# A change to a kernel

A Trainium2 kernel in raw Bass for eight cores. Each change is traced through the code before it is run; then its result is given, and at the end why.

## The inputs

From the reference program:

~~~python
kernel_name = 'mk_prb_d1_jaxref_4096_8fb84b'
def setup_inputs(seed: int = 0):
    np.random.seed(seed)
    _w = jnp.asarray
    def _L0_attn_setup():
        import jax, jax.numpy as jnp
        import numpy as np
        EMB = 4096
        HEADS = 32
        SCALE = 4
        D = EMB // HEADS
        HKV = HEADS // SCALE
        B, S = (2, 2048)
        key = jax.random.key(seed)
        ks = jax.random.split(key, 7)
        std = 0.02
        return {'x': jax.random.normal(ks[0], (B, S, EMB), jnp.float32), 'Wq': jax.random.normal(ks[1], (EMB, D, HEADS), jnp.float32) * std, 'bq': jnp.zeros((D, HEADS), jnp.float32), 'Wk': jax.random.normal(ks[2], (EMB, D, HKV), jnp.float32) * std, 'bk': jnp.zeros((D, HKV), jnp.float32), 'Wv': jax.random.normal(ks[3], (EMB, D, HKV), jnp.float32) * std, 'bv': jnp.zeros((D, HKV), jnp.float32)}
    _L0_attn_in = _L0_attn_setup()
    def _L0_ffn_setup():
        import jax, jax.numpy as jnp
        import numpy as np
        SCALING = 32.0 / 16.0
        def _dequantize(qweight, scales, zeros):
            high = (qweight >> 4).astype(jnp.float32)
            low = (qweight & 15).astype(jnp.float32)
            O, half = qweight.shape
            w = jnp.stack([high, low], axis=-1).reshape(O, half * 2)
            return w * scales.astype(jnp.float32)[:, None] + zeros.astype(jnp.float32)[:, None]
        key = jax.random.key(seed)
        ks = jax.random.split(key, 6)
        B, S, IN, OUT, R = (4, 2048, 4096, 4096, 16)
        x = jax.random.normal(ks[0], (B, S, IN), dtype=jnp.float32)
        qweight = jax.random.randint(ks[1], (OUT, IN // 2), 0, 256, dtype=jnp.int32)
        scales = (jax.random.uniform(ks[2], (OUT,), dtype=jnp.float32) * 0.01 + 0.0001).astype(jnp.float16)
        zeros = (jax.random.normal(ks[3], (OUT,), dtype=jnp.float32) * 0.05).astype(jnp.float16)
        lora_A = jax.random.normal(ks[4], (R, IN), dtype=jnp.float32) * (1.0 / np.sqrt(IN))
        lora_B = jax.random.normal(ks[5], (OUT, R), dtype=jnp.float32) * 0.01
        return {'x': x, 'qweight': qweight, 'scales': scales, 'zeros': zeros, 'lora_A': lora_A, 'lora_B': lora_B}
    _L0_ffn_in = _L0_ffn_setup()
    _d = {
        "L0_attn_x": _L0_attn_in["x"],
        "L0_attn_Wq": _L0_attn_in["Wq"],
        "L0_attn_bq": _L0_attn_in["bq"],
        "L0_attn_Wk": _L0_attn_in["Wk"],
        "L0_attn_bk": _L0_attn_in["bk"],
        "L0_attn_Wv": _L0_attn_in["Wv"],
        "L0_attn_bv": _L0_attn_in["bv"],
        "L0_ffn_qweight": _L0_ffn_in["qweight"],
        "L0_ffn_scales": _L0_ffn_in["scales"],
        "L0_ffn_zeros": _L0_ffn_in["zeros"],
        "L0_ffn_lora_A": _L0_ffn_in["lora_A"],
        "L0_ffn_lora_B": _L0_ffn_in["lora_B"],
    }
    _x0 = _d["L0_attn_x"]
    _d["L0_attn_x"] = jax.random.normal(jax.random.fold_in(jax.random.key(seed), 1), (1, 16384, 4096), dtype=_x0.dtype)
    del _x0
    return _d
~~~

## The kernel

This version passes the check below. Parts that the changes do not touch are left out, as marked.

~~~python
import numpy as np
import ml_dtypes
from contextlib import ExitStack
import concourse.bass as bass
import concourse.mybir as mybir
import concourse.bass_utils as _bu
from concourse.bass_utils import run_bass_kernel_spmd
if not getattr(_bu, "_ldw_patched", False):
    _orig_run_command = _bu.run_command
    def _run_command_ldw(cmd, *a, **kw):
        try:
            cmd = ["--enable-ldw-opt=true" if c == "--enable-ldw-opt=false" else c
# ... lines 13 to 22 left out
I32 = mybir.dt.int32
U8 = mybir.dt.uint8
# ... lines 25 to 29 left out
TOKC = 2048
MT = TOKC // 128
KT = 32
FNB = 8
NU = FNB * MT
NG = TOKC // 16
NH = 2 * NG
INVSQ = 0.08838834764831845
EPS = 1e-5
XS = 512.0
# ... lines 40 to 47 stand in the diff
    q, r = divmod(s - off, period)
    return q if r == 0 and 0 <= q < n else None
def phased(s, phase, period=HP):
    return s + (S0 + phase - s) % period
def unit_end(u):
# ... lines 53 to 98 stand in the diff
    _add.append(_a)
    FIX_LOAD[_load[-1]] = _u
    FIX_ADD[_add[-1]] = _u
ADDS = []
for _u in range(NU):
    ADDS.append((ADDS[-1] if ADDS else 0) + (2 if direct(_u) else 1))
def build_program():
    nc = bass.Bass("TRN2", target_bir_lowering=False)
    xin = nc.dram_tensor("xin", [TOKC, 4096], F32, kind="ExternalInput").ap()
    wq = nc.dram_tensor("wq", [8192, 2048], F32, kind="ExternalInput").ap()
    wk = nc.dram_tensor("wk", [256, 16384], F32, kind="ExternalInput").ap()
    wv = nc.dram_tensor("wv", [256, 16384], F32, kind="ExternalInput").ap()
    qt = nc.dram_tensor("qt", [8192, 1024], I32, kind="ExternalInput").ap()
    aaug = nc.dram_tensor("aaug", [128, 544], F32, kind="ExternalInput").ap()
    lorabt = nc.dram_tensor("lorabt", [16, 4096], F32, kind="ExternalInput").ap()
    bqin = nc.dram_tensor("bqin", [1, 4096], F32, kind="ExternalInput").ap()
    bkin = nc.dram_tensor("bkin", [1, 1024], F32, kind="ExternalInput").ap()
    bvin = nc.dram_tensor("bvin", [128, 8], F32, kind="ExternalInput").ap()
    scin = nc.dram_tensor("scin", [1, 4096], F16, kind="ExternalInput").ap()
    zrin = nc.dram_tensor("zrin", [1, 4096], F16, kind="ExternalInput").ap()
    identin = nc.dram_tensor("identin", [128, 128], BF16, kind="ExternalInput").ap()
    maskin = nc.dram_tensor("maskin", [128, 4], BF16, kind="ExternalInput").ap()
    selin = nc.dram_tensor("selin", [128, 512], BF16, kind="ExternalInput").ap()
    lscin = nc.dram_tensor("lscin", [17, 1], F32, kind="ExternalInput").ap()
    out_h = nc.dram_tensor("out", [TOKC, 4096], F32, kind="ExternalOutput").ap()
# ... lines 124 to 130 stand in the diff
        psum = lambda *a: ctx.enter_context(nc.psum_tensor(*a))
        XB = 16512
        TB = XB + 131072
        def sb(name, shape, dtype, off):
# ... lines 135 to 141 stand in the diff
        xt0 = sb("xt0", [128, 4096], F32, TB + 32768)
        xt1 = sb("xt1", [128, 4096], F32, TB + 49152)
        xns = sb("xns", [128, 4096], BF16, TB + 65536)
        scl = sb("scl", [128, 512], F16, TB + 73728)
# ... lines 146 to 153 stand in the diff
        kst = sb("kst", [128, 2, 4, 128], BF16, TB)
        qst = sb("qst", [128, 2, 4, 128], BF16, TB + 2048)
        vt = sb("vt", [128, 2, 9, 128], BF16, TB + 4096)
# ... lines 157 to 161 left out
        ods = sb("ods", [128, 9, 128], F32, TB + 17920)
        og = sb("og", [128, 1024], BF16, TB + 22528)
        ffw = sb("ffw", [128, 3, 4, 2048], U8, TB + 24576)
        raw = sb("raw", [128, 2, 1024], I32, TB + 49152)
# ... lines 166 to 170 left out
        l1b = sb("l1b", [128, TOKC], BF16, TB + 75776)
# ... lines 172 to 189 left out
        sems = []
        def sem(name):
# ... lines 192 to 200 stand in the diff
        s_bzl = sem("bzl")
        s_yl = [sem(f"yl{i}") for i in range(4)]
# ... lines 203 to 206 left out
        s_xn = sem("xn")
        s_tp = sem("tp")
        s_tv = sem("tv")
        s_ta = sem("ta")
        s_wl = [sem(f"wl{i}") for i in range(6)]
        s_wr = sem("wr")
        s_dm = sem("dm")
        s_kq = sem("kq")
        s_ve = sem("ve")
        s_sg = [sem("sg0"), sem("sg1")]
# ... lines 217 to 220 left out
        s_abf = sem("abf")
        s_ones = sem("ones")
# ... lines 223 to 229 stand in the diff
        s_sc = [sem("sc0"), sem("sc1")]
        s_bz = [sem("bz0"), sem("bz1")]
# ... lines 232 to 236 left out
        s_add = sem("add")
# ... lines 238 to 240 left out
        s_v = [sem("v0"), sem("v1")]
# ... lines 242 to 253 left out
        s_og = sem("og")
        s_ogs = sem("ogs")
# ... lines 256 to 258 left out
        s_fs = [sem("fs0"), sem("fs1")]
        nc.all_engine_barrier()
# ... lines 261 to 266 stand in the diff
                e.wait_ge(s_wr, 3 * blk_i + part + 1)
            else:
                e.wait_ge(s_dm, 16 * (blk_i + 1))
        def sg_free(e, n):
            if n >= 2:
                e.wait_ge(s_sg[n % 2], 16 * (n // 2))
        def nth(u, n):
            return sum(1 for w in range(MT, u + 1) if w % n == u % n)
# ... lines 275 to 279 left out
        def out_rows(u):
# ... lines 281 to 292 stand in the diff
                    e.wait_ge(s_ws, i - 1)
                e.dma_start(out=wraw[:, i % 2, :],
                            in_=wq[i * 128:(i + 1) * 128, :]).then_inc(s_wa[i % 2], 16)
            def wq_store(q):
                nb, r = divmod(q, 16)
# ... lines 298 to 301 left out
            def wq_next(i):
                if i + 2 < 64:
                    wq_load(i + 2)
                if i % 2 == 1:
                    wq_store(i // 2)
            def raw_load(n):
                if n >= 2:
                    e.wait_ge(s_dq, n - 1)
                e.dma_start(out=raw[:, n % 2, :],
                            in_=qt[n * 128:(n + 1) * 128, :]).then_inc(s_raw[n % 2], 16)
            def y_store(u):
# ... lines 313 to 320 stand in the diff
                for j in range(4):
# ... lines 322 to 360 stand in the diff
            e.wait_ge(s_wst[0], 16 * 16)
            e.wait_ge(s_wst[1], 16 * 16)
# ... lines 363 to 373 stand in the diff
            def kq_load(b):
                if b >= 2:
                    e.wait_ge(s_B, 8 * (b - 1))
                for dst, src in ((kst, kd), (qst, qd)):
                    rows = src[b * 64:(b + 1) * 64, :].rearrange(
                        "(s t) (g d) -> (t g) s d", s=4, g=8)
                    e.dma_start(out=dst[:, b % 2], in_=rows).then_inc(s_kl[b % 2], 16)
# ... lines 381 to 389 stand in the diff
                    stored(e, u - 3)
# ... lines 391 to 396 left out
            for s in range(-LEAD, DENSE + TAIL):
                for u in X_AT.get(s, ()):
                    x_load(u)
                nb = hit(s, -400 - 512, 512, FNB)
                if nb is not None and nb >= 2:
                    if nb >= 3:
                        e.wait_ge(s_t1, 16 * (nb - 1))
                    e.dma_start(out=sc[:, nb % 2, :],
                                in_=scin[:, nb * 512:(nb + 1) * 512].to_broadcast([128, 512])
                                ).then_inc(s_sc[nb % 2], 16)
                if s in RAW_AT:
                    raw_load(RAW_AT[s])
# ... lines 409 to 427 stand in the diff
                        continue
                    nb, m = divmod(u, MT)
                    i = DIRECT.index(u)
                    e.wait_ge(s_ogs, 16 * (m + 1))
# ... lines 432 to 436 left out
                for u in LOW_AT.get(s - 13, ()):
# ... lines 438 to 453 left out
            for i in range(2):
                e.wait_ge(s_fs[i], 16 * ((len(FIXUP) - i + 1) // 2))
        def pe_prog(e):
            def turn(m):
                for q in range(4):
                    e.wait_ge(s_xn, 2 * m + 1 + q // 2)
# ... lines 460 to 465 left out
                    ins.then_inc(s_tp, 1)
# ... lines 467 to 469 left out
            def bank_free(n):
# ... lines 471 to 474 left out
                else:
                    p = n - 4
                    if p < 32:
                        e.wait_ge(s_kq, p + 1)
                    elif p < 64:
                        e.wait_ge(s_ve, p - 31)
                    else:
                        e.wait_ge(s_kq, p - 31)
            def oct_ready(o):
                e.wait_ge(s_wl[o % 6], 16 * (o // 6 + 1))
            e.wait_ge(s_cst, 64)
            def low_rank_0(u):
                e.wait_ge(s_t1, u + 1)
                e.wait_ge(s_l1e, u + 1)
                if u == 0:
                    e.wait_ge(s_bzl, 32)
                e.matmul(bank0(u), l1b[:, u * 128:(u + 1) * 128], bzl,
                         start=True, stop=True, skip_group_check=True).then_inc(s_l2, 1)
            for m in range(MT + 1):
                if m < MT:
                    turn(m)
                if m >= 1:
# ... lines 497 to 499 left out
                    if u == 0:
                        e.wait_ge(s_abf, 16)
# ... lines 502 to 510 left out
                    for c in range(8):
                        if u == 0:
                            e.wait_ge(s_dq, c + 1)
# ... lines 514 to 572 left out
            def dense(s):
# ... lines 574 to 587 left out
                if m == 0 and q == 0:
                    e.wait_ge(s_dq, 8 * nb + c + 1)
                k = 2 * c + q % 2 + 16 * (q // 2)
                hb = 2 * nb - 1 + c // 4
# ... lines 592 to 606 left out
            def scores(H):
# ... lines 608 to 611 left out
                else:
                    e.wait_ge(s_kq, 64)
# ... lines 614 to 641 left out
            def values(H):
                g, hh = divmod(H, 2)
# ... lines 644 to 650 stand in the diff
                        e.wait_ge(s_ones, 1)
                    else:
                        e.wait_ge(s_ev, g)
                for j in (2 * hh, 2 * hh + 1):
                    for i in range(4):
                        t = 4 * j + i
                        ins = e.matmul(pa[32 * i:32 * i + 9, j * 128:(j + 1) * 128],
                                       vt[:, m % 2, :, (g % 8) * 16 + t],
# ... lines 659 to 661 left out
            for s in range(DENSE + TAIL):
                k = hit(s, S0, HP, NH + 2)
# ... lines 664 to 677 left out
        def dve_prog(e):
            def tile_stats(m):
                if m >= 1:
                    e.wait_ge(s_st, 3 * m)
                for j in range(8):
                    if j % 2 == 0:
                        e.wait_ge(s_x[m % 2][j // 2], 16 * (m // 2 + 1))
# ... lines 685 to 689 left out
                if m >= 1:
                    e.wait_ge(s_xn, 2 * m)
# ... lines 692 to 694 left out
                e.tensor_scalar(rstd[:, 1:2], mv[:, 0:1], rstd[:, 0:1], -1.0, ALU.mult,
                                ALU.mult).then_inc(s_rs, 1)
            def tile_evict(m):
                for q in range(2):
                    e.wait_ge(s_tp, 4 * m + q + 1)
                    e.tensor_copy(xnT[:, 8 * q:8 * q + 8, m * 128:(m + 1) * 128],
                                  pt[q].rearrange("p (k t) -> p k t", k=8)).then_inc(s_tv, 1)
# ... lines 702 to 707 stand in the diff
                                ALU.add).then_inc(s_kq, 1)
            def wq_sum1(i):
                e.wait_ge(s_wa[i % 2], 16 * (i // 2 + 1))
                e.tensor_tensor(wraw[:, i % 2, 0:1024], wraw[:, i % 2, 0:1024],
                                wraw[:, i % 2, 1024:2048], ALU.add).then_inc(s_ws1, 1)
            def wq_sum2(i):
# ... lines 714 to 716 left out
                    e.wait_ge(s_wst[q % 2], 16 * (q // 2))
# ... lines 718 to 732 stand in the diff
                elif c < 4:
                    if nb >= 3:
                        e.wait_ge(s_main, 16 * (nb - 1))
                    else:
# ... lines 737 to 747 stand in the diff
                    e.wait_ge(s_lz, 2)
                e.wait_ge(s_l1, m + 1)
                e.tensor_scalar(l1b[0:17, m * 128:(m + 1) * 128], ps[0:17, 1536:1664], lsc[:, 0:1],
                                None, ALU.mult).then_inc(s_l1e, 1)
            def scale_0(u):
# ... lines 753 to 758 left out
                e.tensor_tensor(tl[:, u % 2, :], ps[:, b * 512:(b + 1) * 512], scl,
                                ALU.mult).then_inc(s_t1, 1)
            def add_low_0(u):
                e.wait_ge(s_l2, u + 1)
                e.wait_ge(s_t1, u + 1)
# ... lines 764 to 778 stand in the diff
                if m + 1 < MT:
                    tile_stats(m + 1)
                if 1 <= m <= MT:
# ... lines 782 to 800 stand in the diff
            e.wait_ge(s_zero, 2)
            i = 0
            for mg in range(8):
                for _ in range(3):
# ... lines 805 to 807 left out
                for n in range(4 * mg, 4 * mg + 4):
                    kq_evict(n)
            while i < 52:
# ... lines 811 to 813 left out
            for mg in range(4):
                for _ in range(3):
# ... lines 816 to 818 left out
                for n in range(64 + 4 * mg, 68 + 4 * mg):
# ... lines 820 to 826 stand in the diff
                hh = H % 2
                e.wait_ge(s_A, H + 1)
                dst = mx[:, hh, 64 * hh:64 * hh + 64].rearrange("p (j c) -> p j c", j=2)[:, :, 0:4]
                e.reduce_max(dst, ps[:, hh * 1024:(hh + 1) * 1024].rearrange(
# ... lines 831 to 839 left out
            def scale(u):
                nb, m = divmod(u, MT)
                e.wait_ge(s_main, u + 1)
                if m == 0:
                    e.wait_ge(s_sc[nb % 2], 16 * ((nb - 1) // 2 + 1))
                if u >= MT + 2:
                    e.wait_ge(s_add, ADDS[u - 2] - (1 if direct(u - 2) else 0))
                e.tensor_tensor(tt[:, u % 2, :], pd[u % 3][:, :], sc[:, nb % 2, :],
                                ALU.mult).then_inc(s_t1, 1)
            def add_low(u):
                e.wait_ge(s_l2, u + 1)
                e.wait_ge(s_t1, u + 1)
                e.tensor_tensor(tt[:, u % 2, :], pd[u % 3][:, :], tt[:, u % 2, :],
                                ALU.add).then_inc(s_t2, 1)
# ... lines 854 to 870 stand in the diff
                if H is not None:
                    row_max(H)
# ... lines 873 to 898 stand in the diff
                             scale=1.0 / (XS * XS)).then_inc(s_sq, 1)
                e.wait_ge(s_rs, m + 1)
                if m >= 1:
                    e.wait_ge(s_tp, 4 * m)
                for h in range(2):
                    e.activation(xns[:, h * 2048:(h + 1) * 2048], xt[m % 2][:, h:4096:2],
                                 AF.Identity, bias=rstd[:, 1:2],
                                 scale=rstd[:, 0:1]).then_inc(s_xn, 1)
                for q in range(2, 4):
                    e.wait_ge(s_tp, 4 * m + q + 1)
# ... lines 909 to 914 stand in the diff
                tg, ct = divmod(r, 4)
                h = 4 * vb + ct
                e.wait_ge(s_dm, n + 1)
                sg_free(e, n)
# ... lines 919 to 928 stand in the diff
                if H >= 2:
                    e.wait_ge(s_av, H - 1)
                e.activation(et[:, hh * 1024:(hh + 1) * 1024],
                             ps[:, hh * 1024:(hh + 1) * 1024], AF.Exp,
                             scale=INVSQ / (XS * XS)).then_inc(s_ex, 1)
            def evict_av(g):
# ... lines 935 to 939 left out
                rows = od[g * 16:(g + 1) * 16, :].rearrange(
                    "(j i) (h d) -> i h j d", i=4, h=9)
                for i in range(4):
                    e.dma_start(out=rows[i],
                                in_=avs[32 * i:32 * i + 9, :].rearrange("h (j d) -> h j d", j=4)
                                ).then_inc(s_as, 16)
            for s in range(DENSE + TAIL):
                H = hit(s, S0 + HP + 1, HP, NH)
                if H is not None:
                    exps(H)
                g = hit(s, S0 + 3 * HP + 2, 2 * HP, NG)
                if g is not None:
# ... lines 952 to 973 stand in the diff
                if o < 16:
                    src, nb = (wk, blk_i) if blk_i < 2 else (wv, blk_i - 2)
                else:
                    src, nb = wqs_d, blk_i - 4
                    for i in range(2):
                        e.wait_ge(s_wst[i], 16 * (8 * nb + 2 * part + 2))
# ... lines 980 to 985 stand in the diff
                    stored(e, m - 4)
                e.tensor_copy(xrl[:, m % 4, :], xt[m % 2][:, 0:512]).then_inc(s_cp, 1)
            def add_x_0(u):
                e.wait_ge(s_t2, u + 1)
                e.wait_ge(s_cp, u + 1)
# ... lines 991 to 997 stand in the diff
                if m == MT - 2:
                    e.wait_ge(s_xn, 2 * (MT - 1))
# ... lines 1000 to 1006 left out
                if m >= 2:
# ... lines 1008 to 1019 stand in the diff
                    e.wait_ge(s_l2, 16 * (nb - 1))
                e.dma_start(out=bz[0:16, nb % 2, :],
                            in_=lorabt[:, nb * 512:(nb + 1) * 512]).then_inc(s_bz[nb % 2], 16)
                e.dma_start(out=bz[16:17, nb % 2, :],
                            in_=zrin[:, nb * 512:(nb + 1) * 512]).then_inc(s_bz[nb % 2], 16)
# ... lines 1025 to 1028 left out
            e.memset(vt[:, :, 8, :], 1.0).then_inc(s_ones, 1)
            e.wait_ge(s_cst, 64)
            def diagonal(g, dst, src, prior, prior_n):
# ... lines 1032 to 1035 left out
                e.tensor_tensor(dst, src[:, b % 2, g % 4, :].unsqueeze(1).broadcast_to([128, 4, 128]),
                                mask[:, 0:4].unsqueeze(2).broadcast_to([128, 4, 128]),
                                ALU.mult).then_inc(s_kb, 1)
            def add_x(u):
                nb, m = divmod(u, MT)
                e.wait_ge(s_t2, u + 1)
                e.wait_ge(s_xr[u % 3], 16 * nth(u, 3))
                e.tensor_tensor(xr[:, u % 3, :], xr[:, u % 3, :], tt[:, u % 2, :],
                                ALU.add).then_inc(s_add, 1)
                if direct(u):
# ... lines 1046 to 1049 left out
                    e.tensor_tensor(y, y, ogl[:, i % 2, :].unsqueeze(2).broadcast_to([128, 128, 4]),
                                    ALU.add).then_inc(s_add, 1)
            def add_og(u):
# ... lines 1053 to 1059 stand in the diff
            for s in range(DENSE + TAIL):
                g = hit(s, S0 - HP + 1, 2 * HP, NG)
                if g is not None:
                    diagonal(g, kbd, kst, s_A, 2 * g)
                g = hit(s, S0 + 1, 2 * HP, NG)
                if g is not None:
                    diagonal(g, qbd, qst, s_B, 2 * g)
                for u in LOW_AT.get(s - 7, ()):
# ... lines 1068 to 1070 left out
                nb = hit(s, -300 - 512, 512, FNB)
# ... lines 1072 to 1080 left out
def _host_layouts(Wq, bq, Wk, bk, Wv, bv, qweight, lora_A, lora_B):
# ... lines 1082 to 1099 left out
    return dict(wq=np.ascontiguousarray(wq_t), wk=np.ascontiguousarray(wk_t),
                wv=np.ascontiguousarray(wv_t), bqin=np.ascontiguousarray(bq_p),
                bkin=np.ascontiguousarray(bk_p), bvin=np.ascontiguousarray(bv_p),
                qt=np.ascontiguousarray(qt_t), aaug=np.ascontiguousarray(aaug_t),
                lorabt=np.ascontiguousarray(lora_B.T))
# ... lines 1105 to 1136 left out
~~~

## The check

Each version is built for the chip and then run in the instruction-level simulator with its race detector on. The run must end, and the outputs must be finite and agree with the reference within bounds. A version can fail by a data race, a semaphore race, a deadlock, NaN or inf, wrong values, a read of memory that it has not written, or a refusal by the build. The simulator fills memory that was never written with NaN and refuses most reads of bytes that still belong to an earlier tile. The race detector takes semaphore waits and drains, with what follows from them, as order. Queue order serves between TensorE's matmuls and transposes, except in the row-tile case below; on another engine it does not order a compute instruction's write after an earlier compute instruction's read, whatever the distance. It also counts as data races, when nothing orders them, two engines on one PSUM bank and 32-partition quadrant, reads included; two matmuls from different row tiles of one tiling mode into one bank and quadrant; and two Pool instructions in which different Q7 cores both read or both write the same 16 partitions, the cores being counted from each operand's start partition. A wait on an engine's compute instruction covers its earlier compute instructions. Most reads of SBUF or PSUM bytes last written under another tensor's name are refused, padding included.

## Change 1, to the kernel above

~~~diff
--- before.py
+++ after.py
@@ -40,8 +40,8 @@
 DENSE = (NU - MT) * KT
 S0 = 40
 HP = 13
-AT_MT = 8
-AT_LONG = 10
+AT_MT = 6
+AT_LONG = AT_MT + 1
 LEAD = 96
 TAIL = 160
 def hit(s, off, period, n):
@@ -53,46 +53,75 @@
     return 32 * (u - MT + 1) + (28 if u % MT == MT - 2 else 0)
 def x_slot(u):
     return low_slot(u - 3) + 22 if u >= MT + 3 else -90 + 32 * (u - MT)
+def scale_slot(u):
+    s = unit_end(u) + 1
+    return s if (s - S0) % HP in range(1, AT_MT + 1) else phased(s, 2)
 def low_slot(u):
     if u < MT:
         return -1000
-    ready = unit_end(u) + 6
     if u % MT == MT - 2:
+        ready = scale_slot(u) + 5
         return phased(ready, 0) if ready < S0 + HP * (NH - 1) else unit_end(u) + 18
+    ready = scale_slot(u) + 5
     k = -(-(ready - S0) // (2 * HP)) * 2
     return S0 + HP * max(k, 2) if k <= NH else unit_end(u) + 18
-def dequant_slot(n):
-    nb, c = divmod(n, 8)
-    b = 512 * (nb - 2)
-    if c < 4:
-        return phased(b + 60 + 100 * c, AT_LONG)
-    return phased(b + 457, AT_LONG) + HP * (c - 4)
+def long_slot(p):
+    return S0 + HP * p + AT_LONG
+NPER = DENSE // HP + 12
+STEPS = {}
+_scaled = {(scale_slot(u) - S0) // HP for u in range(MT, NU)
+           if (scale_slot(u) - S0) % HP > 2}
+def _place(step, first, last):
+    free = [p for p in range(first, last) if p not in STEPS]
+    calm = [p for p in free if p not in _scaled]
+    p = (calm or free)[0]
+    STEPS[p] = [step]
+    return p
+for _nb in range(2, FNB):
+    _b = 512 * (_nb - 2)
+    _p = -(-(_b + 458 - S0 - AT_LONG) // HP)
+    for _c in range(4, 8):
+        STEPS[_p + _c - 4] = [("split", 8 * _nb + _c, h) for h in range(2)]
+for _m in range(MT):
+    _p = 16 * _m + 19
+    for _i in range(5):
+        _p = _place(("recip", _m) if _i == 0 else ("out", _m, _i - 1), _p + 1, _p + 12)
+for _nb in range(2, FNB):
+    _b = 512 * (_nb - 2)
+    for _c in range(4):
+        for _h in range(2):
+            _p = -(-(_b + 60 + 96 * _c + 40 * _h - S0 - AT_LONG) // HP)
+            _place(("split", 8 * _nb + _c, _h), _p, _p + 9)
+STEP_AT = {long_slot(p): v for p, v in STEPS.items()}
+OUT_AT = {v[1:]: s for s, l in STEP_AT.items() for v in l if v[0] == "out"}
+RECIP_OF = {s: v[1] for s, l in STEP_AT.items() for v in l if v[0] == "recip"}
+OUT_OF = {s: m for (m, i), s in OUT_AT.items() if i == 3}
+SPLIT_AT = {v[1]: s for s, l in sorted(STEP_AT.items()) for v in l if v[0] == "split"}
 def og_slot(m):
-    return S0 + HP * (16 * m + 20) + AT_LONG
+    return OUT_AT[m, 3]
 def direct(u):
-    return low_slot(u) + 7 > og_slot(u % MT) + 2 * HP + 35
-DEQ_AT = {dequant_slot(n): n for n in range(16, 64)}
-RAW_AT = {dequant_slot(n - 2) + 10: n for n in range(18, 64)}
+    return low_slot(u) + 7 > og_slot(u % MT) + 35
+RAW_AT = {SPLIT_AT[n - 2] + 10: n for n in range(18, 64)}
+SCALE_AT = {scale_slot(u): u for u in range(MT, NU)}
 LOW_AT = {}
 for _u in range(MT, NU):
     LOW_AT.setdefault(low_slot(_u), []).append(_u)
 X_AT = {}
 for _u in range(MT + 1, NU):
     X_AT.setdefault(x_slot(_u), []).append(_u)
-UNIT_AT = {unit_end(u): u for u in range(MT, NU)}
 DIRECT = [u for u in range(NU) if direct(u)]
 FIXUP = [u for m in range(MT) for u in range(m, NU, MT) if not direct(u)]
 FIX_LOAD = {}
 FIX_ADD = {}
 _load, _add = [], []
 for _u in FIXUP:
-    _s = max(og_slot(_u % MT) - 14, low_slot(_u) + 27)
+    _s = max(og_slot(_u % MT) - 2 * HP - 14, low_slot(_u) + 27)
     if _load:
         _s = max(_s, _load[-1] + 3)
     if len(_load) >= 2:
         _s = max(_s, _add[-2] + 9)
     _load.append(_s)
-    _a = max(og_slot(_u % MT) + 2 * HP, _s + 16)
+    _a = max(og_slot(_u % MT), _s + 16)
     if _add:
         _a = max(_a, _add[-1] + 4)
     _a = phased(_a, HP + 7, 2 * HP)
@@ -124,7 +153,8 @@
     wqs_d = nc.dram_tensor("wqs_d", [256, 16384], BF16, kind="Internal").ap()
     qd = nc.dram_tensor("qd", [TOKC, 1024], BF16, kind="Internal").ap()
     kd = nc.dram_tensor("kd", [TOKC, 1024], BF16, kind="Internal").ap()
-    vd = nc.dram_tensor("vd", [2048, 1024], BF16, kind="Internal").ap()
+    vd = nc.dram_tensor("vd", [4096, 512], BF16, kind="Internal").ap()
+    bd = nc.dram_tensor("bd", [1, 2048], BF16, kind="Internal").ap()
     od = nc.dram_tensor("od", [TOKC, 1152], F32, kind="Internal").ap()
     ogd = nc.dram_tensor("ogd", [TOKC, 1024], BF16, kind="Internal").ap()
     with ExitStack() as ctx:
@@ -135,7 +165,11 @@
             return nc.alloc_sbuf_tensor_at(name, shape, dtype, offset=off).ap()
         xnT = sb("xnT", [128, KT, TOKC], BF16, XB)
         ffw0 = sb("ffw0", [128, 2, 4, 2048], U8, TB)
-        rawl = sb("rawl", [128, 4, 1024], I32, TB + 16384)
+        rawl = [sb(f"rawl{i}", [128, 1024], I32, TB + off) for i, off in
+                enumerate((16384, 20480, 8192, 12288, 28672))]
+        bqs = sb("bqs", [1, 4096], F32, TB)
+        bks = sb("bks", [1, 1024], F32, TB + 16384)
+        bsum = sb("bsum", [1, 2048], BF16, TB + 75776)
         abf = sb("abf", [128, KT, 17], BF16, TB + 16384)
         tl = sb("tl", [128, 2, 512], F32, TB + 18432)
         xrl = sb("xrl", [128, 4, 512], F32, TB + 24576)
@@ -146,8 +180,6 @@
         bzl = sb("bzl", [128, 512], BF16, TB + 74752)
         ring = sb("ring", [128, 48, 512], BF16, TB)
         wraw = sb("wraw", [128, 2, 2048], F32, TB + 49152)
-        bqraw = sb("bqraw", [128, 4096], F32, TB + 49152)
-        bkraw = sb("bkraw", [128, 1024], F32, TB + 65536)
         wsum = sb("wsum", [128, 2, 2, 512], BF16, TB + 65536)
         bias = sb("bias", [128, 4, 512], BF16, TB + 69632)
         stg = sb("stg", [128, 2, 512], BF16, TB + 73728)
@@ -192,9 +224,10 @@
             sems.append(ctx.enter_context(nc.semaphore("s_" + name)))
             return sems[-1]
         s_cst = sem("cst")
-        s_bk = sem("bk")
-        s_bq = sem("bq")
+        s_br = sem("br")
         s_bias = sem("bias")
+        s_bst = sem("bst")
+        s_bl = sem("bl")
         s_x = [[sem(f"x{i}{j}") for j in range(4)] for i in range(2)]
         s_cp = sem("cp")
         s_scl = sem("scl")
@@ -223,7 +256,7 @@
         s_lz = sem("lz")
         s_l1 = sem("l1")
         s_l1e = sem("l1e")
-        s_rl = [sem(f"rl{i}") for i in range(4)]
+        s_rl = [sem(f"rl{i}") for i in range(8)]
         s_raw = [sem("raw0"), sem("raw1")]
         s_dq = sem("dq")
         s_fr = sem("fr")
@@ -261,6 +294,7 @@
         for i, s_ in enumerate(sems):
             [nc.sync, nc.scalar, nc.vector, nc.tensor, nc.gpsimd][i % 5].sem_clear(s_)
         nc.all_engine_barrier()
+        RAWL = [0, 1, 2, 3, 4, 1, 4, 1]
         def oct_free(e, o):
             blk_i, part = divmod(o, 4)
             if part < 3:
@@ -281,12 +315,6 @@
             nb, m = divmod(u, MT)
             return out_h[m * 128:(m + 1) * 128, nb * 512:(nb + 1) * 512]
         def sp_prog(e):
-            def kq_store(n):
-                blk_i, r = divmod(n, 16)
-                dst, nb = (kd, blk_i) if blk_i < 2 else (qd, blk_i - 4)
-                e.wait_ge(s_kq, n + 1 if blk_i < 2 else n - 31)
-                e.dma_start(out=dst[r * 128:(r + 1) * 128, nb * 512:(nb + 1) * 512],
-                            in_=stg[:, n % 2, :]).then_inc(s_sg[n % 2], 16)
             def wq_load(i):
                 if i >= 2:
                     e.wait_ge(s_ws1, i - 1)
@@ -313,8 +341,6 @@
                 e.wait_ge(s_add, u + 1)
                 e.dma_start(out=out_rows(u), in_=xrl[:, u % 4, :]).then_inc(s_yl[u % 4], 16)
             for m in range(MT):
-                if m == 1:
-                    e.wait_ge(s_x[0][3], 16)
                 if m >= 2:
                     e.wait_ge(s_xn, 2 * (m - 1))
                     e.wait_ge(s_cp, m - 1)
@@ -322,39 +348,24 @@
                     e.dma_start(out=xt[m % 2][:, j * 1024:(j + 1) * 1024],
                                 in_=xin[m * 128:(m + 1) * 128, j * 1024:(j + 1) * 1024]
                                 ).then_inc(s_x[m % 2][j], 16)
-                if m == 1:
+                if m == 2:
                     e.dma_start(out=scl, in_=scin[:, 0:512].to_broadcast([128, 512])
                                 ).then_inc(s_scl, 16)
                 if m >= 4:
                     y_store(m - 4)
             y_store(12)
             y_store(13)
-            e.wait_ge(s_xn, 2 * MT)
+            e.wait_ge(s_tp, 4 * MT)
+            e.dma_start(out=bias.rearrange("p a n -> p (a n)"),
+                        in_=bd.to_broadcast([128, 2048])).then_inc(s_bl, 16)
+            y_store(14)
+            y_store(15)
             e.wait_ge(s_cp, MT)
-            e.wait_ge(s_tp, 4 * MT)
-            e.dma_start(out=bqraw, in_=bqin.to_broadcast([128, 4096])).then_inc(s_bq, 16)
-            e.dma_start(out=bkraw, in_=bkin.to_broadcast([128, 1024])).then_inc(s_bk, 16)
-            y_store(14)
-            e.wait_ge(s_bias, 4)
+            e.wait_ge(s_wl[3], 16)
             wq_load(0)
             wq_load(1)
-            y_store(15)
-            i = 0
-            for mg in range(8):
-                for _ in range(3):
-                    wq_next(i)
-                    i += 1
-                for n in range(4 * mg, 4 * mg + 4):
-                    kq_store(n)
-            while i < 52:
+            for i in range(64):
                 wq_next(i)
-                i += 1
-            for mg in range(4):
-                for _ in range(3):
-                    wq_next(i)
-                    i += 1
-                for n in range(64 + 4 * mg, 68 + 4 * mg):
-                    kq_store(n)
             e.wait_ge(s_ws, 64)
             for n in range(8, 10):
                 raw_load(n)
@@ -363,11 +374,8 @@
             e.dma_start(out=sc[:, 1, :],
                         in_=scin[:, 512:1024].to_broadcast([128, 512])).then_inc(s_sc[1], 16)
             e.dma_start(out=xr[:, 1, :], in_=xin[0:128, 512:1024]).then_inc(s_xr[1], 16)
-            for mg in range(4):
-                for n in range(2 * mg + 10, 2 * mg + 12):
-                    raw_load(n)
-                for n in range(80 + 4 * mg, 84 + 4 * mg):
-                    kq_store(n)
+            for n in range(10, 18):
+                raw_load(n)
             e.wait_ge(s_sg[0], 16 * 48)
             e.wait_ge(s_sg[1], 16 * 48)
             e.wait_ge(s_dm, 96)
@@ -381,9 +389,11 @@
             def v_load(m):
                 if m >= 2:
                     e.wait_ge(s_av, 16 * (m - 1))
-                e.dma_start(out=vt[:, m % 2, 0:8, :],
-                            in_=vd[m * 128:(m + 1) * 128, :].rearrange("p (h t) -> p h t", h=8)
-                            ).then_inc(s_v[m % 2], 16)
+                rows = vd.rearrange("(b t c p) n -> b t p c n", b=2, t=4, c=4)
+                for b in range(2):
+                    e.dma_start(out=vt[:, m % 2, 4 * b:4 * b + 4, :],
+                                in_=rows[b, m // 4][:, :, m % 4 * 128:(m % 4 + 1) * 128]
+                                ).then_inc(s_v[m % 2], 16)
             def x_load(u):
                 nb, m = divmod(u, MT)
                 if u >= MT + 3:
@@ -409,19 +419,19 @@
                 b = hit(s, S0 - 36, 8 * HP, NG // 4)
                 if b is not None and b >= 1:
                     kq_load(b)
-                m = hit(s, S0 - 20, 16 * HP, MT)
+                m = hit(s, S0 - 48, 16 * HP, MT)
                 if m is not None and m >= 1:
                     v_load(m)
-                m = hit(s, og_slot(0) - 30, 16 * HP, MT)
-                if m is not None:
+                if s + 30 in RECIP_OF:
+                    m = RECIP_OF[s + 30]
                     e.wait_ge(s_as, 64 * 8 * (m + 1))
                     if m >= 1:
-                        e.wait_ge(s_og, 3 * m)
+                        e.wait_ge(s_og, 5 * m)
                     e.dma_start(out=ods.rearrange("p h d -> p (h d)"),
                                 in_=od[m * 128:(m + 1) * 128, :]).then_inc(s_od, 16)
-                m = hit(s, og_slot(0) + 2 * HP + 6, 16 * HP, MT)
-                if m is not None:
-                    e.wait_ge(s_og, 3 * (m + 1))
+                if s - 6 in OUT_OF:
+                    m = OUT_OF[s - 6]
+                    e.wait_ge(s_og, 5 * (m + 1))
                     e.dma_start(out=ogd[m * 128:(m + 1) * 128, :], in_=og).then_inc(s_ogs, 16)
                 for u in LOW_AT.get(s + 12, ()):
                     if not direct(u):
@@ -644,7 +654,7 @@
                 m = g // 8
                 e.wait_ge(s_ex, H + 1)
                 if H % 16 == 0:
-                    e.wait_ge(s_v[m % 2], 16 * (m // 2 + 1))
+                    e.wait_ge(s_v[m % 2], 32 * (m // 2 + 1))
                 if hh == 0:
                     if g == 0:
                         e.wait_ge(s_zero, 2)
@@ -702,6 +712,8 @@
             def kq_evict(n):
                 blk_i = n // 16
                 e.wait_ge(s_dm, n + 1)
+                if n == 0:
+                    e.wait_ge(s_bl, 16)
                 sg_free(e, n)
                 e.tensor_tensor(stg[:, n % 2, :], ps[:, (n % 4) * 512:(n % 4 + 1) * 512],
                                 bias[:, blk_i if blk_i < 2 else blk_i - 2, :],
@@ -718,15 +730,24 @@
                 e.tensor_tensor(wsum[:, q % 2, i % 2, :], wraw[:, i % 2, 0:512],
                                 wraw[:, i % 2, 512:1024], ALU.add).then_inc(s_ws, 1)
             def split_0(n):
-                e.wait_ge(s_rl[n % 4], 16 * (n // 4 + 1))
-                src = rawl[:, n % 4, :].bitcast(U8)[:, 0:4096:4]
+                e.wait_ge(s_rl[n], 16)
+                if n == 0:
+                    e.wait_ge(s_bias, 4)
+                elif n == 4:
+                    e.wait_ge(s_dq, 4)
+                src = rawl[RAWL[n]].bitcast(U8)[:, 0:4096:4]
                 e.tensor_scalar(ffw0[:, n // 4, n % 4, 0:1024], src, 4, None,
                                 ALU.logical_shift_right)
                 e.tensor_scalar(ffw0[:, n // 4, n % 4, 1024:2048], src, 15, None,
                                 ALU.bitwise_and).then_inc(s_dq, 1)
-            def split(n):
+            def split(n, half):
                 nb, c = divmod(n, 8)
                 hb = 2 * nb - 1 + c // 4
+                src = raw[:, n % 2, :].bitcast(U8)[:, 0:4096:4]
+                if half == 1:
+                    e.tensor_scalar(ffw[:, hb % 3, c % 4, 1024:2048], src, 15, None,
+                                    ALU.bitwise_and).then_inc(s_dq, 1)
+                    return
                 e.wait_ge(s_raw[n % 2], 16 * (n // 2 - 3))
                 if nb == 1:
                     e.wait_ge(s_dm, 80)
@@ -737,11 +758,8 @@
                         e.wait_ge(s_dm, 96)
                 else:
                     e.wait_ge(s_fr, 4 * (nb - 2) + c - 3)
-                src = raw[:, n % 2, :].bitcast(U8)[:, 0:4096:4]
                 e.tensor_scalar(ffw[:, hb % 3, c % 4, 0:1024], src, 4, None,
                                 ALU.logical_shift_right)
-                e.tensor_scalar(ffw[:, hb % 3, c % 4, 1024:2048], src, 15, None,
-                                ALU.bitwise_and).then_inc(s_dq, 1)
             def lora_evict(m):
                 if m == 0:
                     e.wait_ge(s_cst, 64)
@@ -764,15 +782,26 @@
                 b = (u + 2) % 3
                 e.tensor_tensor(tl[:, u % 2, :], ps[:, b * 512:(b + 1) * 512], tl[:, u % 2, :],
                                 ALU.add).then_inc(s_t2, 1)
+            e.wait_ge(s_br, 32)
+            e.tensor_scalar(bsum[:, 0:1024], bks, XS, None, ALU.mult).then_inc(s_bias, 1)
+            e.tensor_tensor(bqs[:, 0:2048], bqs[:, 0:2048], bqs[:, 2048:4096],
+                            ALU.add).then_inc(s_bias, 1)
+            e.wait_ge(s_bias, 2)
+            e.tensor_tensor(bqs[:, 0:1024], bqs[:, 0:1024], bqs[:, 1024:2048],
+                            ALU.add).then_inc(s_bias, 1)
+            e.wait_ge(s_bias, 3)
+            e.tensor_scalar(bsum[:, 1024:2048], bqs[:, 0:1024], XS, None,
+                            ALU.mult).then_inc(s_bias, 1)
             tile_stats(0)
-            for n in range(4):
-                split_0(n)
             tile_evict(0)
             tile_stats(1)
-            for n in range(4, 8):
+            for n in range(5):
+                split_0(n)
+            tile_evict(1)
+            for n in range(5, 8):
                 split_0(n)
             for m in range(1, MT + 2):
-                if 2 <= m <= MT:
+                if 3 <= m <= MT:
                     tile_evict(m - 1)
                 if m >= 2:
                     scale_0(m - 2)
@@ -782,19 +811,6 @@
                     lora_evict(m - 1)
                 if m >= 2:
                     add_low_0(m - 2)
-            e.wait_ge(s_bk, 16)
-            e.tensor_scalar(bias[:, 0:2, :].rearrange("p a n -> p (a n)"), bkraw, XS, None,
-                            ALU.mult).then_inc(s_bias, 1)
-            e.wait_ge(s_bq, 16)
-            e.tensor_tensor(bqraw[:, 0:2048], bqraw[:, 0:2048], bqraw[:, 2048:4096],
-                            ALU.add).then_inc(s_bias, 1)
-            e.wait_ge(s_bias, 2)
-            e.tensor_tensor(bqraw[:, 0:1024], bqraw[:, 0:1024], bqraw[:, 1024:2048],
-                            ALU.add).then_inc(s_bias, 1)
-            e.wait_ge(s_bias, 3)
-            e.tensor_scalar(bias[:, 2:4, :].rearrange("p a n -> p (a n)"), bqraw[:, 0:1024],
-                            XS, None, ALU.mult).then_inc(s_bias, 1)
-            e.wait_ge(s_bias, 4)
             e.memset(mx, 0.0).then_inc(s_zero, 1)
             e.wait_ge(s_ta, 2 * MT)
             e.memset(pa[:, :], 0.0).then_inc(s_zero, 1)
@@ -820,7 +836,8 @@
                     kq_evict(n)
             for mg in range(4):
                 for n in range(2 * mg + 8, 2 * mg + 10):
-                    split(n)
+                    split(n, 0)
+                    split(n, 1)
                 for n in range(80 + 4 * mg, 84 + 4 * mg):
                     kq_evict(n)
             def row_max(H):
@@ -854,17 +871,17 @@
             def attn_recip(m):
                 e.wait_ge(s_od, 16 * (m + 1))
                 e.reciprocal(ods[:, 8, :], ods[:, 8, :]).then_inc(s_og, 1)
-            def attn_out(m, half):
-                e.wait_ge(s_og, 3 * m + 1)
-                if m >= 1 and half == 0:
+            def attn_out(m, i):
+                e.wait_ge(s_og, 5 * m + 1)
+                if m >= 1 and i == 0:
                     e.wait_ge(s_ogs, 16 * m)
                     n_fix = sum(1 for u in FIXUP if u % MT < m)
                     if n_fix:
                         e.wait_ge(s_fx, n_fix)
-                d = slice(64 * half, 64 * half + 64)
+                d = slice(32 * i, 32 * i + 32)
                 e.tensor_tensor(og.rearrange("p (d h) -> p d h", h=8)[:, d, :],
                                 ods[:, 0:8, d].rearrange("p h d -> p d h"),
-                                ods[:, 8, d].unsqueeze(2).broadcast_to([128, 64, 8]),
+                                ods[:, 8, d].unsqueeze(2).broadcast_to([128, 32, 8]),
                                 ALU.mult).then_inc(s_og, 1)
             for s in range(DENSE + TAIL):
                 H = hit(s, S0 + 1, HP, NH)
@@ -873,26 +890,28 @@
                 H = hit(s, S0 + AT_MT + 1, HP, NH)
                 if H is not None:
                     max_rows(H)
-                if s - 1 in UNIT_AT:
-                    scale(UNIT_AT[s - 1])
+                if s in SCALE_AT:
+                    scale(SCALE_AT[s])
                 for u in LOW_AT.get(s - 2, ()):
                     add_low(u)
-                if s in DEQ_AT:
-                    split(DEQ_AT[s])
-                m = hit(s, og_slot(0), 16 * HP, MT)
-                if m is not None:
-                    attn_recip(m)
-                for half in range(2):
-                    m = hit(s, og_slot(0) + HP * (half + 1), 16 * HP, MT)
-                    if m is not None:
-                        attn_out(m, half)
+                for what, n, *part in STEP_AT.get(s, ()):
+                    if what == "split":
+                        split(n, *part)
+                    elif what == "recip":
+                        attn_recip(n)
+                    else:
+                        attn_out(n, *part)
         def act_prog(e):
+            e.dma_start(out=bks, in_=bkin).then_inc(s_br, 16)
+            e.dma_start(out=bqs, in_=bqin).then_inc(s_br, 16)
             e.dma_start(out=ident, in_=identin).then_inc(s_cst, 16)
             e.dma_start(out=mask, in_=maskin).then_inc(s_cst, 16)
             e.dma_start(out=bvs, in_=bvin).then_inc(s_cst, 16)
             e.dma_start(out=lsc, in_=lscin).then_inc(s_cst, 16)
             e.wait_ge(s_eps, 1)
             e.activation(lnc[:, 4:5], epsc, AF.Sqrt)
+            e.wait_ge(s_bias, 4)
+            e.dma_start(out=bd, in_=bsum).then_inc(s_bst, 16)
             for m in range(MT):
                 e.wait_ge(s_st, 3 * m + 2)
                 e.activation(std, mv[:, 1:2], AF.Sqrt, bias=epsc,
@@ -909,6 +928,14 @@
                     e.activation(xnT[:, 8 * q:8 * q + 8, m * 128:(m + 1) * 128],
                                  pt[q].rearrange("p (k t) -> p k t", k=8),
                                  AF.Identity).then_inc(s_ta, 1)
+            def kq_store(n):
+                blk_i, r = divmod(n, 16)
+                dst, nb = (kd, blk_i) if blk_i < 2 else (qd, blk_i - 4)
+                e.wait_ge(s_kq, n + 1 if blk_i < 2 else n - 31)
+                e.dma_start(out=dst[r * 128:(r + 1) * 128, nb * 512:(nb + 1) * 512],
+                            in_=stg[:, n % 2, :]).then_inc(s_sg[n % 2], 16)
+            for n in range(32):
+                kq_store(n)
             e.wait_ge(s_cst, 64)
             for n in range(32, 64):
                 vb, r = divmod(n - 32, 16)
@@ -919,10 +946,10 @@
                 e.activation(stg[:, n % 2, :], ps[:, (n % 4) * 512:(n % 4 + 1) * 512],
                              AF.Identity, bias=bvs[:, h:h + 1], scale=1.0 / XS).then_inc(s_ve, 1)
                 e.wait_ge(s_ve, n - 31)
-                e.dma_start(out=vd[tg * 512:(tg + 1) * 512, h * 128:(h + 1) * 128].rearrange(
-                    "(m p) t -> p m t", p=128),
-                    in_=stg[:, n % 2, :].rearrange("p (m t) -> p m t", m=4)
-                ).then_inc(s_sg[n % 2], 16)
+                e.dma_start(out=vd[(n - 32) * 128:(n - 31) * 128, :],
+                            in_=stg[:, n % 2, :]).then_inc(s_sg[n % 2], 16)
+            for n in range(64, 96):
+                kq_store(n)
             def exps(H):
                 hh = H % 2
                 e.wait_ge(s_B, H + 1)
@@ -952,22 +979,12 @@
                     evict_av(g)
         def pool_prog(e):
             e.memset(epsc, EPS / (XS * XS)).then_inc(s_eps, 1)
-            e.memset(l1b, 0.0).then_inc(s_lz, 1)
             e.memset(bzl, 0.0).then_inc(s_lz, 1)
-            def raw_load_0(n):
-                if n >= 4:
-                    e.wait_ge(s_dq, n - 3)
-                e.dma_start(out=rawl[:, n % 4, :],
-                            in_=qt[n * 128:(n + 1) * 128, :]).then_inc(s_rl[n % 4], 16)
-            e.wait_ge(s_x[0][2], 16)
-            for n in range(8):
-                raw_load_0(n)
-            e.wait_ge(s_lz, 2)
-            e.dma_start(out=bzl[0:16, :], in_=lorabt[:, 0:512]).then_inc(s_bzl, 16)
-            e.dma_start(out=bzl[16:17, :], in_=zrin[:, 0:512]).then_inc(s_bzl, 16)
-            e.wait_ge(s_dq, 5)
-            e.dma_start(out=abf.rearrange("p k r -> p (k r)"), in_=aaug).then_inc(s_abf, 16)
-            e.wait_ge(s_dq, 8)
+            def raw_load_0(n, split):
+                if split:
+                    e.wait_ge(s_dq, split)
+                e.dma_start(out=rawl[RAWL[n]],
+                            in_=qt[n * 128:(n + 1) * 128, :]).then_inc(s_rl[n], 16)
             def octet(o):
                 a = (o + 4) % 6
                 blk_i, part = divmod(o, 4)
@@ -980,6 +997,8 @@
                 e.dma_start(out=ring[:, a * 8:(a + 1) * 8, :].rearrange("p k n -> p (k n)"),
                             in_=src[nb * 128:(nb + 1) * 128, part * 4096:(part + 1) * 4096]
                             ).then_inc(s_wl[o % 6], 16)
+            def oct_landed(o):
+                e.wait_ge(s_wl[o % 6], 16 * (o // 6 + 1))
             def keep_x(m):
                 e.wait_ge(s_x[m % 2][0], 16 * (m // 2 + 1))
                 if m >= 4:
@@ -991,7 +1010,21 @@
                 e.tensor_tensor(xrl[:, u % 4, :], xrl[:, u % 4, :], tl[:, u % 2, :],
                                 ALU.add).then_inc(s_add, 1)
             keep_x(0)
+            e.wait_ge(s_bst, 16)
+            e.memset(l1b, 0.0).then_inc(s_lz, 1)
+            e.wait_ge(s_x[1][2], 16)
+            for n in range(5):
+                raw_load_0(n, 0)
             keep_x(1)
+            e.wait_ge(s_lz, 2)
+            e.dma_start(out=bzl[0:16, :], in_=lorabt[:, 0:512]).then_inc(s_bzl, 16)
+            e.dma_start(out=bzl[16:17, :], in_=zrin[:, 0:512]).then_inc(s_bzl, 16)
+            e.wait_ge(s_dq, 1)
+            e.dma_start(out=abf.rearrange("p k r -> p (k r)"), in_=aaug).then_inc(s_abf, 16)
+            raw_load_0(5, 2)
+            raw_load_0(6, 5)
+            raw_load_0(7, 6)
+            e.wait_ge(s_dq, 8)
             for m in range(1, MT + 2):
                 if m + 1 < MT:
                     keep_x(m + 1)
@@ -1008,12 +1041,15 @@
                     add_x_0(m - 2)
             e.wait_ge(s_l1, MT)
             e.wait_ge(s_add, MT)
+            oct_landed(3)
             octet(4)
             for i in range(4):
                 e.wait_ge(s_yl[i], 64)
             octet(5)
             for o in range(6, 24):
                 oct_free(e, o - 6)
+                if o % 4 == 0:
+                    oct_landed(o - 1)
                 octet(o)
             def bz_load(nb):
                 if nb >= 3:
@@ -1053,7 +1089,7 @@
                 nb, m = divmod(u, MT)
                 i = FIXUP.index(u)
                 e.wait_ge(s_fl[i % 2], 16 * (i // 2 + 1))
-                e.wait_ge(s_og, 3 * (m + 1))
+                e.wait_ge(s_og, 5 * (m + 1))
                 y = fy[:, i % 2, :].rearrange("p (c j) -> p c j", j=4)
                 e.tensor_tensor(y, y, og[:, nb * 128:(nb + 1) * 128].unsqueeze(2).broadcast_to(
                     [128, 128, 4]), ALU.add).then_inc(s_fx, 1)
~~~

### Trace

1. The diff, hunk by hunk.
   - Constants: `AT_MT` 8 to 6, `AT_LONG` to 7.
   - Schedule: new `scale_slot`, `long_slot`, `STEPS`, `SCALE_AT`; `UNIT_AT` and `DEQ_AT` go.
   - DRAM: `vd` becomes [4096, 512]; `bd` is new.
   - SBUF: `rawl` becomes five buffers; `bqs`, `bks`, `bsum` are new; `bqraw` and `bkraw` go.
   - Semaphores: `s_br`, `s_bst`, `s_bl` are new, `s_rl` grows to eight, and `RAWL` maps loads to buffers.
   - SP: `kq_store` leaves, `bias` is loaded from `bd`, `v_load` is split in two, and the `ods`/`og` slots are derived from steps.
   - PE: the `s_v` wait counts by 32.
   - DVE: bias sums first, `split_0` reordered, `split` in halves, `attn_out` in quarters, `scale` driven by `SCALE_AT`.
   - ACT: bias DMAs, `kq_store`, new `vd` rows.
   - Pool: reordered prologue, `oct_landed`; `s_og` counts by 5.

2. Bias path. `bqs` covers TB to TB+16384, `bks` the next 4096 bytes, and `bsum` TB+75776 to +79872, the bytes of `l1b`. DVE waits `s_br` 32, both loads, and raises `s_bias` to 4. ACT waits 4 and stores `bd`. Does the `l1b` memset hit `bsum` under that DMA? Pool runs `e.wait_ge(s_bst, 16)` first, so no. Is `bd` complete before SP reads it? SP waits `s_tp` 64. Later `tile_stats` calls follow `lora_evict(0)`, which waits `s_lz` 2, raised after `s_bst`; they feed `s_rs`, `s_xn` and then `s_tp`. The chain is ordered.

3. `bias` is at TB+69632 to +73728, inside `xns`. `s_tp` 64 ends every transpose read of it, and each of those followed its ACT write. DVE reads `bias` only in `kq_evict`, whose n == 0 call waits `s_bl` 16. Closed.

4. Raw prologue. Buffer offsets are 16384, 20480, 8192, 12288, 28672, with `RAWL = [0, 1, 2, 3, 4, 1, 4, 1]`. Loads 0 to 4 follow `s_bst`, so the bias reads are over.
   - `split_0(4)` writes `ffw0` at 8192, over buffer 2; it waits `s_dq` 4, so splits 2 and 3 have finished.
   - Load 5 reuses buffer 1 after `s_dq` 2, load 6 buffer 4 after 5, load 7 buffer 1 after 6.
   - `abf` overlies buffer 0 and loads after `s_dq` 1.
   - `keep_x(2)` writes `xrl` slot 2 at 28672, after `s_dq` 8.
   
   Nothing is open here. For progress, DVE needs loads 0 to 4, which depend on `s_x[1][2]` and `s_bst`, neither of which waits on a split.

5. `wraw` over `xt1`: removing `s_xn` 32 leaves `s_tp` 64, which implies it through `turn`, and `s_cp` 16 covers Pool. The new `s_wl[3]` wait on SP: octets 0 to 3 precede `oct_landed(3)` on Pool, so it can be met. Octet 9 raises the same semaphore, but it needs `s_dm` 16, hence `kq_evict` calls that stand behind `wq` sums fed by SP after this wait. Ordered.

6. `kq_store` on ACT: stores 0 to 31, then the V evictions, then 64 to 95, in the order of the `stg` slots; `sg_free` keeps n-2 complete before n.

7. V layout. The store puts row block n-32 = 16*vb + 4*tg + ct. The load indexes `(b t c p)`, that is 16b + 4t + c, and takes columns `m % 4 * 128`. Head 4b + c lands in `vt` 4b + c. Two DMAs give 32, and PE waits `32 * (m // 2 + 1)`. Agreed.

8. `scale_slot`. It returns `unit_end(u) + 1` if its phase is 1 to 6, else the next slot of phase 2. The table is `SCALE_AT = {scale_slot(u): u for u in range(MT, NU)}`, one unit per slot. Can two units share a slot? An ordinary pair is 32 slots apart and the shift is at most 8, so not those. Units with u % 16 == 14 get 28 extra slots, so they end only 4 before the next unit.

9. Running these pairs. For u = 16*nb + 14, `unit_end + 1` is 512*nb - 3 with phase (5*nb - 4) mod 13: nb = 1 gives 1, nb = 2 gives 6, nb = 3 gives 11.
   - u = 62: `unit_end` = 32*47 + 28 = 1532; s = 1533; 1533 - 40 = 1493 = 13*114 + 11, phase 11, outside 1 to 6. `phased(1533, 2)` = 1533 + (42 - 1533) % 13 = 1533 + 4 = 1537.
   - u = 63: `unit_end` = 32*48 = 1536; s = 1537; 1497 = 13*115 + 2, phase 2, kept.
   
   Both slots are 1537. The later key overwrites the earlier, so `SCALE_AT[1537]` is 63 and `scale(62)` is never emitted. nb = 5 repeats it: u = 94 goes from 2557 (phase 8) to 2564, u = 95 from 2561 (phase 12) to 2564.

10. The consequence. `scale` is the only raise of `s_t1` in the dense phase. Units 0 to 61 bring it to 62, and `scale(63)` to 63. `low_slot(62)`: ready 1542, phase 7, so 1548. `low_slot(63)`: ready 1542, ceil(1502/26) = 58, k = 116, slot 40 + 13*116 = 1548. `LOW_AT[1548]` is [62, 63], and DVE runs both at s = 1550. `add_low(62)` waits `s_t1` 63, which unit 63's raise supplies, so it would add a stale `tt[0]`. `add_low(63)` runs `e.wait_ge(s_t1, u + 1)`, 64. The next raise is `scale(64)`, with `unit_end` 1568 and slot 1569 or later, behind this wait on the same DVE stream. No other engine raises `s_t1`, so DVE waits for ever.

11. Is a race met before this? The missing `scale(62)` also drops its `s_add` wait for unit 60's `tt[0]`. `scale(63)` waits for `add_x(61)`, a later Pool instruction than `add_x(60)`, which covers it. The stale sum reaches an output only if the run ends, which it cannot. PE's dense `low_rank` waits are in left-out lines; the DVE wait alone is decisive.

12. Forecast: the prologue, bias and V changes hold together. The dictionary collision at slot 1537 drops a unit on every schedule, and `add_low(63)` then stands on a count that only a later instruction of its own queue can supply. A hang is expected, ahead of any comparison of values.

Verdict before the run: it deadlocks (chance of passing: 3 in 100).

### Result

The version deadlocked.

~~~text
DeadlockException: Deadlock detected!
simulate(): machine quiescent with 5 timeline(s) still parked — deadlock:
  Core 0: PE waits for DVE, DVE waits for PE.
  Core 0: PE is stuck at I-11830 (EventSemaphore, just before kernel.py:615): s_t1 (Sem168) is 63 and must be >= 64. DVE I-20081 (TensorTensor, kernel.py:864) would add 1, but comes 22 instructions after I-20059, where DVE is stuck; 62 more instructions would add to it.
  Core 0: DVE is stuck at I-20059 (EventSemaphore, just before kernel.py:869): s_l2 (Sem169) is 63 and must be >= 64. PE I-11831 (Matmult, kernel.py:615) would add 1, but comes 1 instruction after I-11830, where PE is stuck; 64 more instructions would add to it.
  Core 0: ACT is stuck at I-22622 (EventSemaphore, just before kernel.py:958): s_B (Sem189) is 116 and must be >= 117. PE I-11875 (Matmult, kernel.py:648) would add 1, but comes 45 instructions after I-11830, where PE is stuck; 139 more instructions would add to it.
  Core 0: PL is stuck at I-24377 (EventSemaphore, just before kernel.py:1079): s_t2 (Sem170) is 63 and must be >= 64. DVE I-20061 (TensorTensor, kernel.py:869) would add 1, but comes 2 instructions after I-20059, where DVE is stuck; 64 more instructions would add to it.
  Core 0: SP is stuck at I-1077 (EventSemaphore, just before kernel.py:449): s_add (Sem174) is 68 and must be >= 69. PL I-24379 (TensorTensor, kernel.py:1079) would add 1, but comes 2 instructions after I-24377, where PL is stuck; 110 more instructions would add to it.
~~~

## Trying a fix

Steps 8 to 10 found it: slot 1537 drops `scale(62)`. Hence PE's `s_t1` is 63, not 64, and DVE waits for `s_l2` 64. Every unit must be emitted. Behind it, `attn_out(14, 0)` at slot 3232 awaits a fixup placed at 3310, so fixups need every period.

~~~diff
--- before.py
+++ after.py
@@ -103,5 +103,7 @@
     return low_slot(u) + 7 > og_slot(u % MT) + 35
 RAW_AT = {SPLIT_AT[n - 2] + 10: n for n in range(18, 64)}
-SCALE_AT = {scale_slot(u): u for u in range(MT, NU)}
+SCALE_AT = {}
+for _u in range(MT, NU):
+    SCALE_AT.setdefault(scale_slot(_u), []).append(_u)
 LOW_AT = {}
 for _u in range(MT, NU):
@@ -125,5 +127,5 @@
     if _add:
         _a = max(_a, _add[-1] + 4)
-    _a = phased(_a, HP + 7, 2 * HP)
+    _a = phased(_a, 7, HP)
     _add.append(_a)
     FIX_LOAD[_load[-1]] = _u
@@ -891,6 +893,6 @@
                 if H is not None:
                     max_rows(H)
-                if s in SCALE_AT:
-                    scale(SCALE_AT[s])
+                for u in SCALE_AT.get(s, ()):
+                    scale(u)
                 for u in LOW_AT.get(s - 2, ()):
                     add_low(u)
~~~

Lists keep both units at 1537 and 2564, in order, before their low-rank adds. Seven fixups of m = 13 now run from 3154 to 3232 instead of 3310, so `attn_out(14, 0)` no longer waits for later Pool work. The load rule `_add[-2] + 9` still holds. The new risk is fixups sharing slots with `add_x`, and left-out store slots that likely follow `FIX_ADD`. No semaphore count or space changes. Chance of passing: 77 in 100.

The patched version passed the check.

The pass confirms the lists: they cure the fault and give up nothing of the change. The second hunk, `_a = phased(_a, 7, HP)`, was not tested alone, so neither the wait of `attn_out(14, 0)` as a second deadlock nor its need is proven. That fault also presumes that the left-out Pool lines follow `FIX_ADD`, which the cause leaves unsaid. The patched version was not run on a chip.

## Why change 1 failed

The rule comes from the code: a wait needs an increment that does not stand behind it. Before the change, `UNIT_AT` was keyed by `unit_end`, where units 62 and 63 have 1532 and 1536, so neither replaced the other. A chip should hang too, since without the increment of `scale(62)` PE and DVE wait on each other; the Trainium skill's page on debugging hangs lists unsatisfiable waits as a cause.

The trace in hindsight. The forecast was right, and steps 8 to 10 decided it: the slots 1537 and 2564, `s_t1` at 63 and `low_slot` 1548 all recount. The message's 1 + 62 remaining raises equal units 64 to 127 less unit 94, so the second collision is confirmed.

Step 12 is false in "stands on a count that only a later instruction of its own queue can supply": DVE is stopped at `s_l2`, 63 of 64, which PE's I-11831 raises, and PE is the one that waits for `s_t1`. Step 10 passed over that earlier wait; its `s_t1` wait would be unmet as well.

Step 5 rests partly on left-out DVE and PE lines; the patched version's pass found no fault there. Step 11 left PE's dense waits open, and the message settles them. Its claim that the stale sum reaches an output "only if the run ends" is not shown: Pool stands before the add of unit 63, past `add_x(62)`, and SP's store lines are left out; a run that does not end is only never compared.

To carry over. When a change keys a schedule table by a computed slot that rounds or moves entries, evaluate the slot for neighbours that lie closest, here units 14 and 15 of a group, and check that a plain dictionary does not drop one and its semaphore increment.
